# A change to a kernel

A Trainium2 kernel in raw Bass. Each change is traced through the code before it is run; then its result is given, and at the end why.

## The inputs

From the reference program:

~~~python
kernel_name = 'mk_decoder_preln_d2_seqx_r8_99a5a8'
~~~

The reference program's inputs, by name, type and shape:

~~~text
x: float32 [4, 256, 256]
ctx_2048: float32 [4, 256, 256]
itok_BxS_13_99985: int32 [4, 256]
L0_attn_Wqkv: float32 [256, 768]
L0_attn_Wo: float32 [256, 256]
L0_ffn_Wg: float32 [16, 256]
L0_ffn_W1: float32 [16, 176, 256]
L0_ffn_W3: float32 [16, 176, 256]
L0_ffn_W2: float32 [16, 256, 176]
L0_ffn_Ws1: float32 [352, 256]
L0_ffn_Ws3: float32 [352, 256]
L0_ffn_Ws2: float32 [256, 352]
L1_attn_w_qkv: float32 [768, 256]
L1_attn_w_proj: float32 [256, 256]
L1_ffn_w_gate: float32 [1024, 256]
L1_ffn_w_up: float32 [1024, 256]
L1_ffn_w_down: float32 [256, 1024]
L1_ffn_ln_weight: float32 [1024]
~~~

## The kernel

This version passes the check below. Parts that the changes do not touch are left out, as marked.

~~~python
from contextlib import ExitStack
import numpy as np
import concourse.bass as bass
from concourse import mybir
ALU = mybir.AluOpType
ACT = mybir.ActivationFunctionType
AX = mybir.AxisListType
F32 = mybir.dt.float32
F16 = mybir.dt.float16
BF16 = mybir.dt.bfloat16
I32 = mybir.dt.int32
U32 = mybir.dt.uint32
# ... lines 13 to 15 left out
B, S, D = 4, 256, 256
# ... lines 17 to 24 left out
MOE_ROWS = E0 * INTER + SHARED
MOE_TILES = -(-MOE_ROWS // P)
MOE_PAD = MOE_TILES * P
E1, F1 = 4, 256
HASH_TILES = E1 * F1 // P
# ... lines 30 to 71 left out
        self.sem, self.per = sem, per
    def at(self, turn, k):
        return turn * self.per + k
def decoder(nc, x, tok, w0, wg, ctxT, w1, w3, w2, tern, lnw, const, ident16, sel0, sel1, out):
    ctx = ExitStack()
    with ctx:
# ... lines 78 to 216 left out
        ps = ctx.enter_context(nc.psum_tensor("ps", [P, 8, 512], F32))
# ... lines 218 to 231 left out
        d_lnw = sig("d_lnw")
# ... lines 233 to 249 left out
        x_ok = sig("x_ok")
# ... lines 251 to 277 left out
        q_ev = sig("q_ev")
# ... lines 279 to 299 left out
        e_dn = sig("e_dn")
# ... lines 301 to 315 left out
        def head(it):
            b = it % B
            return (b if b < 2 else 3 * b - 3) if it < B else 3 * B + (2 * b - 1 if b else 0)
# ... lines 319 to 329 left out
        def _(sp):
# ... lines 331 to 360 left out
            sp.wait_ge(x_ok.sem, 2 * B + 2)
            sp.dma_start(lnwb[:, :], lnw[None, :].to_broadcast([P, INNER])).then_inc(d_lnw.sem, 16)
# ... lines 363 to 367 left out
        def _(g):
            def rsqrt_ln(ln):
                g.wait_ge(moments.sem, ln + 1)
                g.tensor_tensor(ve[:, :], mv[:, :, 1], half[:, 8:10], ALU.add).then_inc(veps.sem, 1)
                g.wait_ge(veps.sem, ln + 1)
                g.tensor_tensor(rstd[:, :], ve[:, :], half[:, 0:2], ALU.pow).then_inc(rstd_ok.sem, 1)
# ... lines 374 to 384 left out
            g.memset(kst[:, :, :, 48:64], 0.0)
            g.memset(zero16[:, :], 0.0)
            g.memset(mtok[:, :, :, :], 0.0)
            g.memset(ctk[:, :, :], 1.0).then_inc(k_pool.sem, 1)
            g.wait_ge(k_pool.sem, 1)
            for vt in vts:
                g.memset(vt[:, :, :, HD:HD + 1], 1.0).then_inc(k_pool.sem, 1)
            rsqrt_ln(head(0))
            g.wait_ge(c_amax.sem, 1)
            g.partition_all_reduce(cam2[:, :], cam[:, :], P, RMAX).then_inc(c_all.sem, 1)
            g.wait_ge(d_ctx.sem, 16)
            g.tensor_scalar(ch[:, :, :, :], cs[:, :, :, :], 1.0, None, ALU.mult).then_inc(c_hi.sem, 1)
            g.wait_ge(c_hi.sem, 1)
            g.tensor_tensor(cl[:, :, :, :], cs[:, :, :, :], ch[:, :, :, :], ALU.subtract).then_inc(c_lo.sem, 1)
            rsqrt_ln(head(1))
            for b in range(B):
                if b:
                    rsqrt_ln(router(b - 1))
                split_lo(b, 0)
                split_lo(b, 1)
                rsqrt_ln(context(b))
                if b < B - 2:
                    rsqrt_ln(head(b + 2))
                split_lo(b, 2)
            rsqrt_ln(router(B - 1))
            n = 0
            g.wait_ge(abs_ok.sem, B)
            g.wait_ge(cw_ok.sem, B + 1)
            g.partition_all_reduce(aall[:, :], asum[:, :], P, RADD).then_inc(p_step.sem, 1)
            g.wait_ge(p_step.sem, 1)
            g.tensor_tensor(wsc[:, 2:5], aall[:, 2:8:2], aall[:, 3:8:2], ALU.add).then_inc(p_step.sem, 1)
            g.wait_ge(p_step.sem, 2)
            g.tensor_scalar(wms[:, 2:5], wsc[:, 2:5], 1.0 / (INNER * D), 1e-5, ALU.mult, ALU.max)
            g.tensor_scalar(wms[:, 0:1], aall[:, 0:1], 1.0 / (QKV * D), 1e-5, ALU.mult, ALU.max)
            g.tensor_scalar(wms[:, 1:2], aall[:, 1:2], 1.0 / (D * D), 1e-5, ALU.mult, ALU.max).then_inc(p_step.sem, 1)
# ... lines 420 to 425 stand in the diff
                parts = [(0, QKV * KT, 0), (QKV * KT, TERN, 1)] if n == 0 else [(0, TERN, n + 1)]
                w = tstage[:, n % 2, :]
                for a, z, k in parts:
                    g.tensor_scalar(w[:, a:z], w[:, a:z], winv[:, k:k + 1], ROUND, ALU.mult, ALU.add).then_inc(p_step.sem, 1)
                step += len(parts)
                g.wait_ge(p_step.sem, step)
                g.tensor_scalar(w, w, ROUND - 1.0, ROUND + 1.0, ALU.max, ALU.min).then_inc(p_step.sem, 1)
# ... lines 433 to 446 stand in the diff
                    rsqrt_ln(5 * B + b + 1)
                if t >= 2:
                    g.wait_ge(f_q.sem, t - 1)
                for c in range(2):
                    g.wait_ge(f_h.sem, f_h.at(t, c + 1))
                    g.tensor_tensor(fw[:, j, c * 512:(c + 1) * 512], fh[:, j, c * 512:(c + 1) * 512],
                                    lnwb[:, c * 512:(c + 1) * 512], ALU.mult).then_inc(f_w.sem, 1)
                g.wait_ge(f_sq.sem, t + 1)
                g.tensor_tensor(sse[:, j:j + 1], ssq[:, j:j + 1], half[:, 10:11], ALU.add).then_inc(p_step.sem, 1)
                g.wait_ge(p_step.sem, step + t + 1)
                g.tensor_tensor(rms[:, j:j + 1], sse[:, j:j + 1], half[:, 0:1], ALU.pow).then_inc(f_p.sem, 1)
        @block.tensor
        def _(pe):
            def turn32(src, ready, value, bank=7):
                pe.wait_ge(ready, value)
                for kt in range(KT):
                    for j in range(JT):
                        mm = pe.transpose(ps[:, bank, kt * S + j * P:kt * S + (j + 1) * P],
                                          src[:, j, kt * P:(kt + 1) * P], ident)
                mm.then_inc(fT.sem, 1)
            def turn16(turn):
                pe.wait_ge(q_ok.sem, turn + 1)
                for kt in range(KT):
                    for j in range(JT):
                        mm = pe.transpose(bank16(7)[:, kt * S + j * P:kt * S + (j + 1) * P],
                                          qq[:, j, kt * P:(kt + 1) * P], id16[:, :])
                mm.then_inc(q_T.sem, 1)
            def three(out_ap, lh, ll, rh, rl):
                terms = [(lh, rh), (lh, rl), (ll, rh)]
                for n, (a, c) in enumerate(terms):
                    for kt in range(KT):
                        mm = pe.matmul(out_ap, a(kt), c(kt), start=(n == 0 and kt == 0), stop=(n == 2 and kt == KT - 1))
                return mm
            def unit(n):
                first = 8 * (n // 3)
# ... lines 482 to 574 left out
            def first_turn(it):
                if it < B:
                    turn32(y, y_ok.sem, head(it) + 1)
                else:
                    turn16(q_head(it - B))
            def project(it, j):
                if j == 0:
                    pe.wait_ge(f_lo.sem if it < B else q_ev.sem, (head(it) if it < B else q_head(it - B)) + 1)
                else:
                    pe.wait_ge(rope_ok.sem, rope_ok.at(it, 1))
                    pe.wait_ge(v_ok.sem, v_ok.at(it, 1))
                lh = lambda kt: yTh[:, kt, j * P:(j + 1) * P]
                ll = lambda kt: yTl[:, kt, j * P:(j + 1) * P]
                for bank, a, z in ((6, 0, 512), (7, 512, QKV)):
                    if it < B:
                        mm = three(ps[:, bank, 0:z - a], lh, ll, lambda kt: W(w0h, kt, a, z), lambda kt: W(w0l, kt, a, z))
                    else:
                        for kt in range(KT):
                            mm = pe.matmul(ps[:, bank, 0:z - a], lh(kt), wt[:, 0, kt * QKV + a:kt * QKV + z],
                                           start=(kt == 0), stop=(kt == 1))
                mm.then_inc(qkv_ok.sem, 1)
# ... lines 596 to 611 left out
            def phase_a(it, more, router_of=None):
                scores_exp(it, 0)
                if more:
                    if it > B:
                        pe.wait_ge(f_lo.sem, 3 * B + it - B)
                    elif 0 < it < B:
                        pe.wait_ge(x_ok.sem, 2 * it)
                    first_turn(it + 1)
                scores_exp(it, 1)
                if more and it < B:
                    project(it + 1, 0)
# ... lines 623 to 625 left out
                if more and it >= B:
                    project(it + 1, 0)
# ... lines 628 to 635 left out
                if more:
                    project(it + 1, 1)
# ... lines 638 to 657 left out
            def phase_b0(b, more):
# ... lines 659 to 676 left out
                pe.wait_ge(q_ev.sem, b + 1)
# ... lines 678 to 684 left out
            def phase_b1(b, more):
# ... lines 686 to 689 left out
                pe.wait_ge(q_ev.sem, q_output(b) + 1)
# ... lines 691 to 699 left out
            def experts(half_, tiles, first, gate, up, down, sel, weights, sums_read=None, between=()):
                t0 = half_ * 512
# ... lines 702 to 717 left out
                              start=True, stop=True).then_inc(e_c.sem, 1)
                def outer(p, par, done, last):
                    pe.wait_ge(e_lo.sem, done)
                    for j in range(4):
                        for a, c in ((0, 0), (0, 1), (1, 0)):
                            mm = pe.matmul(ps[:, j // 2, (j % 2) * D:(j % 2 + 1) * D],
                                           (hh, hl)[a][:, par, j * P:(j + 1) * P], down(c, p, par),
                                           start=False, stop=last, skip_group_check=True)
                    mm.then_inc(e_dn.sem, 1)
                for par in range(2):
                    products(0, par, first + par - 1 if first else None)
                    if between:
                        between[par]()
                    else:
                        spread(0, par)
                if between:
                    for par in range(2):
                        spread(0, par)
                if sums_read:
                    pe.wait_ge(x_ok.sem, sums_read)
                for k in range(2):
                    pe.matmul(ps[:, k, :], zero16[:, 0:P], zero16[:, :], start=True, stop=False, skip_group_check=True)
                with pe.Fori(1, tiles // 2) as p:
                    for par in range(2):
                        inner(p, par, 2 * p + (first + par - 1))
                        outer(p - 1, par, 2 * p + (first + par - 1), False)
                last = tiles // 2
                if tiles % 2:
                    inner(last, 0, first + tiles - 2)
                for i in range(2 * last - 2, tiles):
                    outer(i // 2, i % 2, first + i + 1, i == tiles - 1)
            pe.wait_ge(d_c.sem, 32)
            W = lambda t, kt, a, z: t[:, kt * QKV + a:kt * QKV + z]
            WO = lambda t, kt: t[:, 1536 + kt * D:1536 + (kt + 1) * D]
            WG = lambda t, kt: t[:, 2048 + kt * E0:2048 + (kt + 1) * E0]
# ... lines 753 to 763 stand in the diff
            pe.wait_ge(k_pool.sem, 3)
            pe.wait_ge(cw_ok.sem, 1)
            for n in range(6):
                scores_max(0, n)
            maxima_turned(0)
            for b in range(B):
                phase_a(b, b < B - 1, b - 1 if b else None)
                phase_b0(b, b < B - 1)
            def last_routed():
                logits(B - 1)
                router_turned(B - 1)
                pe.wait_ge(cw_ok.sem, B + 1)
            pe.wait_ge(wst_lo.sem, 3 * B)
            pe.wait_ge(d_sel0.sem, 16)
            for half_ in range(2):
                experts(half_, MOE_TILES, half_ * MOE_TILES,
                        lambda a, kt, p, par: (wh, wl)[a][0][:, bass.ds(p * 256 + (kt * MOE_PAD + par * P), P)],
                        lambda a, kt, p, par: (wh, wl)[a][1][:, bass.ds(p * 256 + (kt * MOE_PAD + par * P), P)],
                        lambda a, p, par: (wh, wl)[a][2][:, bass.ds(p * 512 + par * D, D)],
                        lambda p, par: sel0s[:, bass.ds(p * 256 + par * P, P)], cT, 2 * B + 1 if half_ else None,
                        () if half_ else (lambda: router_norm_turned(B - 1), last_routed))
            pe.wait_ge(tern_q.sem, 4)
            first_turn(B)
            for j in range(JT):
                project(B, j)
            for u in range(4):
                stack(B, u)
            for n in range(6):
                scores_max(B, n)
            maxima_turned(B)
            for b in range(B):
                phase_a(B + b, b < B - 1)
                phase_b1(b, b < B - 1)
            pe.wait_ge(f_lo.sem, 4 * B)
            cflat = [t[:, :, :, :].rearrange("p e k d -> p (e k d)") for t in (ch, cl)]
            for half_ in range(2):
                experts(half_, HASH_TILES, 2 * MOE_TILES + half_ * HASH_TILES,
                        lambda a, kt, p, par: cflat[a][:, bass.ds(p * 512 + (kt * D + par * P), P)], None,
                        lambda a, p, par: cflat[a][:, bass.ds(p * 512 + par * D, D)],
                        lambda p, par: sel1s[:, bass.ds(p * 256 + par * P, P)], cT1, 3 * B + 3 if half_ else None)
            def gate_up(t):
                b, j = divmod(t, 2)
                pe.wait_ge(q_ev.sem, 3 * B + b + 1)
                for c in range(2):
                    u = 2 * t + c
                    if u >= 3:
                        pe.wait_ge(f_h.sem, u - 2)
                    for w in range(2):
                        for kt in range(KT):
                            mm = pe.matmul(ps[:, 2 * (u % 3) + w, :], fyT[:, b % 2, kt, j * P:(j + 1) * P],
                                           wt[:, 1 + w, kt * INNER + c * 512:kt * INNER + (c + 1) * 512],
                                           start=(kt == 0), stop=(kt == 1))
                        mm.then_inc(f_gu.sem, 1)
            def rounded_turned(b):
                pe.wait_ge(q_ok.sem, 3 * B + b + 1)
                for kt in range(KT):
                    for j in range(JT):
                        mm = pe.transpose(bank16(6)[:, kt * S + j * P:kt * S + (j + 1) * P],
                                          qq[:, j, kt * P:(kt + 1) * P], id16[:, :])
                mm.then_inc(q_T.sem, 1)
            def down(t):
                b, j = divmod(t, 2)
                pe.wait_ge(f_q.sem, t + 1)
                for c in range(8):
                    mm = pe.transpose(bank16(6)[:, c * P:(c + 1) * P], fq[:, j, c * P:(c + 1) * P], id16[:, :])
                mm.then_inc(f_qT.sem, 1)
                if t:
                    pe.wait_ge(f_add.sem, t)
                pe.wait_ge(f_ev.sem, t + 1)
                for c in range(8):
                    mm = pe.matmul(ps[:, 7, 0:D], fqT[:, j, c, :], wt[:, 3, c * D:(c + 1) * D],
                                   start=(c == 0), stop=(c == 7))
                mm.then_inc(f_dn.sem, 1)
            rounded_turned(0)
            gate_up(0)
            for t in range(2 * B):
                if t % 2 and t < 2 * B - 1:
                    rounded_turned(t // 2 + 1)
                if t < 2 * B - 1:
                    gate_up(t + 1)
                if t:
                    down(t - 1)
            down(2 * B - 1)
        @block.scalar
        def _(act):
            first_cols = KT * QKV
            def split_hi(turn, dst, bank=7):
                act.wait_ge(fT.sem, turn + 1)
                act.activation(dst, ps[:, bank, :].rearrange("p (k t) -> p k t", k=KT), ACT.Copy).then_inc(f_hi.sem, 1)
            def quantised(turn):
                act.wait_ge(q_T.sem, turn + 1)
                act.activation(yTh[:, :, :], bank16(7)[:, 0:KT * S].rearrange("p (k t) -> p k t", k=KT),
                               ACT.Copy).then_inc(q_ev.sem, 1)
            def stacks(it, j):
                act.wait_ge(rope_ok.sem, rope_ok.at(it, j + 1))
                q = rr[:, j, 0:D].rearrange("p (h c) -> p h c", h=H)
                k = rr[:, j, D:2 * D].rearrange("p (h c) -> p h c", h=H)
                act.activation(vts[it % 2][:, j, :, 0:HD], ps[:, 7, 0:D].rearrange("p (h c) -> p h c", h=H), ACT.Copy,
                               scale=1.0 if it < B else scal[:, j:j + 1]).then_inc(v_ok.sem, 1)
                for slot in range(2):
                    act.activation(qst[:, j, :, slot * HD:(slot + 1) * HD], q, ACT.Copy)
                    last = act.activation(kst[:, j, :, 2 * slot * HD:(2 * slot + 1) * HD], k, ACT.Copy)
                last.then_inc(qk_hi.sem, 1)
            def turned_queries(it, u):
                act.wait_ge(st_T.sem, st_T.at(it, 2 * u + 1))
                act.activation(qTs[it % 2][:, 4 * u:4 * u + 4, :], bank16(6)[:, :].rearrange("p (a t) -> p a t", a=4),
                               ACT.Copy).then_inc(st_a.sem, 1)
            def maxima_high(it):
                act.wait_ge(mx_ok.sem, mx_ok.at(it, 12))
                for j in range(JT):
                    last = act.activation(mtok[:, j, :, 0:H], nmx[:, j, None, :].to_broadcast([P, 2, H]), ACT.Copy)
                last.then_inc(m_hi.sem, 1)
            def maxima_turned(it):
                act.wait_ge(m_T.sem, m_T.at(it, 1))
                act.activation(mT[:, :], bank16(0, BF16)[:, 0:S], ACT.Copy).then_inc(m_ok.sem, 1)
            def exponentials(it, n):
                act.wait_ge(s_exp.sem, s_exp.at(it, n + 1))
                if n > 3:
# ... lines 882 to 886 left out
            def first_turn(it):
                if it < B:
                    split_hi(head(it), yTh[:, :, :])
# ... lines 890 to 904 left out
                act.activation(wh[n][:, b * W_SLICE:(b + 1) * W_SLICE], stage[:, n, :], ACT.Copy).then_inc(wst_hi.sem, 1)
            def phase_a(it, more, router_of=None):
                exponentials(it, 0)
                if more:
                    first_turn(it + 1)
                exponentials(it, 1)
                if router_of is not None:
                    router_hi(router_of)
                exponentials(it, 2)
                if 0 < it < B:
                    slices(it, 0)
                exponentials(it, 3)
                if router_of is not None:
                    router_exp(router_of)
                if more:
                    stacks(it + 1, 0)
                exponentials(it, 4)
                if more:
                    stacks(it + 1, 1)
                exponentials(it, 5)
                if it == 0:
                    slices(it, 0)
                if more:
                    turned_queries(it + 1, 0)
                    turned_queries(it + 1, 1)
                if it < B:
                    slices(it, 1)
                    slices(it, 2)
            def start(it):
                if it == 0:
                    act.wait_ge(d_wqkv.sem, 16)
                    act.activation(w0h[:, 0:first_cols], w0s[:, 0:first_cols], ACT.Copy).then_inc(w0_hi.sem, 1)
                first_turn(it)
                if it == 0:
                    act.wait_ge(d_w0.sem, 32)
# ... lines 940 to 949 stand in the diff
                maxima_turned(it)
            start(0)
            for b in range(B):
                more = b < B - 1
                phase_a(b, more, b - 1 if b else None)
                split_hi(context(b), yTh[:, :, :])
                if b:
                    router_turned(b - 1)
                quantised(b)
                if more:
                    maxima_high(b + 1)
                    maxima_turned(b + 1)
            router_hi(B - 1)
            router_exp(B - 1)
            router_turned(B - 1)
            def magnitudes(n):
                act.wait_ge(d_abs[n % 2].sem, 16 * (n // 2 + 1))
                if n:
                    act.wait_ge(abs_ok.sem, n)
                w = tstage[:, n % 2, :]
                act.activation(absj[:, 0:1536], w[:, 0:1536], ACT.Abs, accum_out=asum[:, 2 * n:2 * n + 1])
                act.activation(absj[:, 1536:TERN], w[:, 1536:TERN], ACT.Abs,
                               accum_out=asum[:, 2 * n + 1:2 * n + 2]).then_inc(abs_ok.sem, 1)
            def tile(n, par, recycled):
                act.wait_ge(e_a.sem, n + 1)
                act.activation(sil[:, par, :], ps[:, 2 + par, :], ACT.Silu).then_inc(e_sil.sem, 1)
                act.wait_ge(e_hc.sem, n + 1)
                if recycled:
                    act.wait_ge(e_dn.sem, n - 1)
                act.activation(hh[:, par, :], hc[:, par, :], ACT.Copy).then_inc(e_hi.sem, 1)
            def experts(tiles, first, parts=()):
                for par in range(2):
                    tile(first + par, par, first > 0)
                    if par < len(parts):
                        magnitudes(parts[par])
                with act.Fori(1, tiles // 2) as p:
                    for par in range(2):
                        tile(2 * p + (first + par), par, True)
                if tiles % 2:
                    tile(first + tiles - 1, 0, True)
                for part in parts[2:]:
                    magnitudes(part)
            experts(MOE_TILES, 0, range(4))
            experts(MOE_TILES, MOE_TILES)
            start(B)
            for b in range(B):
                more = b < B - 1
                phase_a(B + b, more)
                quantised(q_output(b))
                if more:
                    maxima_high(B + b + 1)
                    maxima_turned(B + b + 1)
                split_hi(3 * B + b, yah[:, :, b * S:(b + 1) * S])
            for half_ in range(2):
                experts(HASH_TILES, 2 * MOE_TILES + half_ * HASH_TILES)
            def rounded_turned(b):
                act.wait_ge(q_T.sem, 3 * B + b + 1)
                act.activation(fyT[:, b % 2, :, :], bank16(6)[:, 0:KT * S].rearrange("p (k t) -> p k t", k=KT),
                               ACT.Copy).then_inc(q_ev.sem, 1)
            def silu(t, c):
                b, j = divmod(t, 2)
                u = 2 * t + c
                act.wait_ge(f_gu.sem, f_gu.at(u, 1))
                act.activation(fs[:, j, c * 512:(c + 1) * 512], ps[:, 2 * (u % 3), :], ACT.Silu,
                               scale=gg[:, b % 2, 0, j:j + 1]).then_inc(f_sil.sem, 1)
            def squares(t):
                j = t % 2
                act.wait_ge(f_h.sem, f_h.at(t, 2))
                act.activation(fsq[:, j, :], fh[:, j, :], ACT.Square, scale=float(INNER) ** -0.5,
                               accum_out=ssq[:, j:j + 1]).then_inc(f_sq.sem, 1)
            def down(t):
                act.wait_ge(f_qT.sem, t + 1)
                act.activation(fqT[:, t % 2, :, :], bank16(6)[:, :].rearrange("p (c t) -> p c t", c=8),
                               ACT.Copy).then_inc(f_ev.sem, 1)
            rounded_turned(0)
            silu(0, 0)
            silu(0, 1)
            for t in range(2 * B):
                more = t < 2 * B - 1
                if t % 2 and more:
                    rounded_turned(t // 2 + 1)
                if more:
                    silu(t + 1, 0)
                squares(t)
                if more:
                    silu(t + 1, 1)
                if t:
                    down(t - 1)
            down(2 * B - 1)
        @block.vector
        def _(dve):
            start, count = [0], [0]
            sites = [0]
            def alone():
                dve.tensor_copy(idle[:, sites[0]:sites[0] + 1], cst[:, 0:1])
                sites[0] += 1
            def link(ins):
                count[0] += 1
                ins.then_inc(v_step.sem, 1)
                dve.wait_ge(v_step.sem, start[0] + count[0])
            TT, TS = dve.tensor_tensor, dve.tensor_scalar
            def to_e4m3(out16, src, e, m):
                for part in range(3):
                    link(to_e4m3_part(out16, src, e, m, part))
                return to_e4m3_part(out16, src, e, m, 3)
            def to_e4m3_part(out16, src, e, m, part):
                if part == 0:
                    return TS(e.bitcast(U32), src.bitcast(U32), 0x7F800000, None, ALU.bitwise_and)
                if part == 1:
                    return TS(m, e, FP8_LEAST, FP8_ROUND, ALU.max, ALU.mult)
                if part == 2:
                    return TT(e, src, m, ALU.add)
                return TT(out16, e, m, ALU.subtract)
            def moments_of(ln, b):
                for j in range(JT):
                    last = dve.bn_stats(st[:, j, :], tile_of(b, j))
                last.then_inc(stats.sem, 1)
                dve.wait_ge(stats.sem, ln + 1)
                for j in range(JT):
                    last = dve.bn_aggr(mv[:, j, :], st[:, j, :])
                last.then_inc(moments.sem, 1)
            def normalised(ln, b, dst=y):
                dve.wait_ge(rstd_ok.sem, ln + 1)
                for j in range(JT):
                    last = TS(dst[:, j, :], tile_of(b, j), mv[:, j, 0:1], rstd[:, j:j + 1], ALU.subtract, ALU.mult)
# ... lines 1075 to 1086 left out
            def token_experts():
                dve.wait_ge(d_sel.sem, 32)
                dve.memset(tge[:, :, 0:1], 1.0)
                dve.memset(tge[:, :, E1:E1 + 1], 0.0)
                link(dve.tensor_copy(tkf[:, :], tki[:, :]))
                for e in range(1, E1):
                    last = TS(tge[:, :, e], tkf[:, :], float(e * (VOCAB // E1)), None, ALU.is_ge)
                link(last)
                TT(toh[:, :, :], tge[:, :, 0:E1], tge[:, :, 1:E1 + 1], ALU.subtract).then_inc(t_ok.sem, 1)
# ... lines 1096 to 1149 left out
            def maxima_low(it):
                dve.wait_ge(m_hi.sem, m_hi.at(it, 1))
                for j in range(JT):
                    last = TT(mtok[:, j, :, H:2 * H], nmx[:, j, None, :].to_broadcast([P, 2, H]), mtok[:, j, :, 0:H], ALU.subtract)
                last.then_inc(m_lo.sem, 1)
# ... lines 1155 to 1165 left out
            def first_norm(it):
                normalised(head(it), it % B)
                if it >= B:
                    int8(y, [(scal[:, :], 0)])
            def first_low(it):
                if it < B:
                    split_lo(head(it), yTl[:, :, :], yTh[:, :, :])
# ... lines 1173 to 1229 left out
            def phase_a(it, more, router_of=None):
# ... lines 1231 to 1233 left out
                if routes:
                    moments_of(router(router_of), router_of)
# ... lines 1236 to 1250 left out
                    context_rounded(0)
                    context_rounded(1)
                if routes:
                    router_groups(router_of)
                if more:
                    queries_keys(it + 1, 1)
                    low_parts(it + 1, 0)
                normal(it, 1)
                if more:
                    low_parts(it + 1, 1)
                if it == 0:
                    context_rounded(2)
                if more:
                    turned_keys(it + 1, 0)
                turned(it, 2)
                if more:
                    turned_keys(it + 1, 1)
                if more and it >= B:
                    maximum(it + 1, 0)
                turned(it, 3)
                normal(it, 2)
                if it == 0:
                    context_rounded(3)
                if more and it >= B:
                    maximum(it + 1, 1)
                normal(it, 3)
                if routes:
                    router_experts(router_of)
                dve.wait_ge(o_ok.sem, o_ok.at(it, 4))
            def next_maxima(it, more, ns):
                for n in ns:
                    if more:
                        maximum(it + 1, n)
            def begin(it):
                if it == 0:
                    dve.wait_ge(d_x.sem, 16)
# ... lines 1287 to 1300 stand in the diff
                    low_parts(it, j)
                for u in range(2):
                    turned_keys(it, u)
                maximum(it, 0)
                moments_of(head(it + 1), 1)
                for n in range(1, 6):
                    maximum(it, n)
                maxima_low(it)
                first_norm(it + 1)
            xj = lambda b: xs[:, bass.ds(2 * b, 2), :]
            blocks = lambda t: t[:, :, :, :].rearrange("p e k (n c) -> p (e k n) c", n=2)
            begin(0)
            dve.wait_ge(d_rest.sem, 16)
            def phase_b0(b, more):
                split_lo(context(b), yTl[:, :, :], yTh[:, :, :])
                next_maxima(b, more, (0, 1))
                dve.wait_ge(att_ok.sem, b + 1)
                TT(xj(b), xj(b), ps[:, 6, :].rearrange("p (j d) -> p j d", j=JT), ALU.add).then_inc(x_ok.sem, 1)
                dve.wait_ge(x_ok.sem, 2 * b + 1)
                moments_of(context(b), b)
                next_maxima(b, more, (2,))
                normalised(context(b), b)
                four = lambda t: t[:, :, :].rearrange("p j (k c) -> p (j k) c", k=KT)
                link(dve.tensor_reduce(am[:, 0:4], four(y), AX.X, ALU.max, apply_absolute_value=True))
                link(TS(sf[:, 0:4], am[:, 0:4], 1e-4, None, ALU.max))
                TS(sd[:, 0:4], sf[:, 0:4], 1.0 / FP8_MAX, None, ALU.mult)
                link(dve.reciprocal(ri[:, 0:4], sf[:, 0:4]))
                link(TS(sc[:, 0:4], ri[:, 0:4], FP8_MAX, None, ALU.mult))
                link(TT(four(qf), four(y), sc[:, 0:4, None].to_broadcast([P, 4, P]), ALU.mult))
                to_e4m3(qq[:, :, :].rearrange("p j d -> p (j d)"), qf[:, :, :].rearrange("p j d -> p (j d)"),
                        rA[:, :], rB[:, :]).then_inc(q_ok.sem, 1)
                if b < B - 2:
                    moments_of(head(b + 2), b + 2)
                next_maxima(b, more, (3, 4, 5))
                for j in range(JT):
                    last = TT(cmb[:, j, :, :], sd[:, 2 * j:2 * j + 2, None].to_broadcast([P, KT, 2]), csw[:, b, :, :], ALU.mult)
                link(last)
                if more:
                    maxima_low(b + 1)
                if b < B - 2:
                    first_norm(b + 2)
                dve.wait_ge(xa_ok.sem, b + 1)
                scaled = rr[:, :, :].rearrange("p j (k n c) -> p (j k n) c", k=KT, n=2)
                link(TT(scaled, ps[:, 6:8, :].rearrange("p j (k n c) -> p (j k n) c", k=KT, n=2),
                        cmb[:, :, :, :].rearrange("p j k n -> p (j k n)")[:, :, None].to_broadcast([P, 8, P]), ALU.mult))
                link(TT(xj(b), xj(b), rr[:, :, 0:D], ALU.add))
                TT(xj(b), xj(b), rr[:, :, D:2 * D], ALU.add).then_inc(x_ok.sem, 1)
                dve.wait_ge(x_ok.sem, 2 * b + 2)
            for b in range(B):
                phase_a(b, b < B - 1, b - 1 if b else None)
                phase_b0(b, b < B - 1)
            moments_of(router(B - 1), B - 1)
            normalised(router(B - 1), B - 1, yr)
            router_low(B - 1)
            router_scores(B - 1)
            router_groups(B - 1)
            router_experts(B - 1)
            def tile(n, par, up):
                dve.wait_ge(e_sil.sem, n + 1)
                if up:
                    dve.wait_ge(e_b.sem, n + 1)
                TT(hb[:, par, :], sil[:, par, :], ps[:, (4 if up else 2) + par, :], ALU.mult).then_inc(e_hb.sem, 1)
                dve.wait_ge(e_hb.sem, n + 1)
                dve.wait_ge(e_c.sem, n + 1)
                TT(hc[:, par, :], hb[:, par, :], ps[:, 6 + par, :], ALU.mult).then_inc(e_hc.sem, 1)
                dve.wait_ge(e_hi.sem, n + 1)
                TT(hl[:, par, :], hc[:, par, :], hh[:, par, :], ALU.subtract).then_inc(e_lo.sem, 1)
            def experts(tiles, first, up, half_):
                for par in range(2):
                    tile(first + par, par, up)
                with dve.Fori(1, tiles // 2) as p:
                    for par in range(2):
                        tile(2 * p + (first + par), par, up)
                if tiles % 2:
                    tile(first + tiles - 1, 0, up)
# ... lines 1376 to 1384 stand in the diff
                it, more = b + B, b < B - 1
                phase_a(it, more)
                int8(o, [(scal[:, :], 1)])
                next_maxima(it, more, (2, 3))
                dve.wait_ge(att_ok.sem, it + 1)
                for j in range(JT):
                    last = dve.scalar_tensor_tensor(tile_of(b, j), ps[:, 6, j * D:(j + 1) * D], scal[:, j:j + 1],
                                                    tile_of(b, j), ALU.mult, ALU.add)
                last.then_inc(x_ok.sem, 1)
# ... lines 1394 to 1411 stand in the diff
            def hidden(t):
                b, j = divmod(t, 2)
                for c in range(2):
                    u = 2 * t + c
                    dve.wait_ge(f_gu.sem, f_gu.at(u, 2))
                    dve.wait_ge(f_sil.sem, u + 1)
                    cols = slice(c * 512, (c + 1) * 512)
                    dve.scalar_tensor_tensor(fh[:, j, cols], ps[:, 2 * (u % 3) + 1, :], gg[:, b % 2, 1, j:j + 1],
                                             fs[:, j, cols], ALU.mult, ALU.mult).then_inc(f_h.sem, 1)
            def largest(t):
                j = t % 2
                dve.wait_ge(f_w.sem, f_w.at(t, 2))
                link(dve.tensor_reduce(ga[:, j:j + 1], fw[:, j, :], AX.X, ALU.max, apply_absolute_value=True))
            def rounded(t):
                j = t % 2
                one = slice(j, j + 1)
                dve.wait_ge(f_p.sem, t + 1)
                link(TS(gb[:, one], ga[:, one], rms[:, one], 1e-5, ALU.mult, ALU.max))
                TS(gf[:, one], gb[:, one], wms[:, 4:5], 1.0 / 127.0, ALU.mult, ALU.mult)
                link(dve.reciprocal(gc[:, one], gb[:, one]))
                link(TS(gd[:, one], gc[:, one], 127.0, rms[:, one], ALU.mult, ALU.mult))
                link(TS(ff[:, j, :], fw[:, j, :], gd[:, one], ROUND, ALU.mult, ALU.add))
                TS(fq[:, j, :], ff[:, j, :], -ROUND, 127.0, ALU.add, ALU.min).then_inc(f_q.sem, 1)
            def added(t):
                b, j = divmod(t, 2)
# ... lines 1437 to 1444 stand in the diff
                if more:
                    moments_of(5 * B + b + 1, b + 1)
                hidden(t)
                if t:
                    largest(t - 1)
                if more:
                    rounded_norm(b + 1)
                if t:
                    rounded(t - 1)
                if t >= 2:
                    added(t - 2)
            largest(2 * B - 1)
            rounded(2 * B - 1)
            added(2 * B - 2)
            added(2 * B - 1)
def kernel(x, ctx_2048, itok_BxS_13_99985, L0_attn_Wqkv, L0_attn_Wo, L0_ffn_Wg, L0_ffn_W1, L0_ffn_W3, L0_ffn_W2,
           L0_ffn_Ws1, L0_ffn_Ws3, L0_ffn_Ws2, L1_attn_w_qkv, L1_attn_w_proj, L1_ffn_w_gate, L1_ffn_w_up,
           L1_ffn_w_down, L1_ffn_ln_weight):
    import concourse.bacc as _bacc
    from concourse.bass_utils import run_bass_kernel_spmd as _run
    def rows(w):
        w = np.asarray(w)
        return np.ascontiguousarray(w.reshape(-1, P, w.shape[1]).transpose(1, 0, 2).reshape(P, -1))
    def padded(w):
        w = np.concatenate([np.asarray(a) for a in w])
        return np.concatenate([w, np.zeros((MOE_PAD - MOE_ROWS, w.shape[1]), w.dtype)])
    ctx = np.asarray(ctx_2048)
    w1 = padded([np.asarray(L0_ffn_W1).reshape(E0 * INTER, D), L0_ffn_Ws1])
    w3 = padded([np.asarray(L0_ffn_W3).reshape(E0 * INTER, D), L0_ffn_Ws3])
    w2 = padded([np.asarray(L0_ffn_W2).transpose(0, 2, 1).reshape(E0 * INTER, D), np.asarray(L0_ffn_Ws2).T])
    sel0, sel1 = selections()
    arrays = {
        "x": np.asarray(x),
        "tok": np.ascontiguousarray(np.asarray(itok_BxS_13_99985).reshape(2 * B, P).T),
        "w0": np.concatenate([rows(L0_attn_Wqkv), rows(L0_attn_Wo)], axis=1),
# ... lines 1480 to 1495 left out
~~~

## The check

Each version is built for the chip and then run in the instruction-level simulator with its race detector on. The run must end, and the outputs must be finite and agree with the reference within bounds. A version can fail by a data race, a semaphore race, a deadlock, NaN or inf, wrong values, a read of memory that it has not written, or a refusal by the build. The simulator fills memory that was never written with NaN and refuses most reads of bytes that still belong to an earlier tile. The race detector takes semaphore waits and drains, with what follows from them, as order. Queue order serves between TensorE's matmuls and transposes, except in the row-tile case below; on another engine it does not order a compute instruction's write after an earlier compute instruction's read, whatever the distance. It also counts as data races, when nothing orders them, two engines on one PSUM bank and 32-partition quadrant, reads included; two matmuls from different row tiles of one tiling mode into one bank and quadrant; and two Pool instructions in which different Q7 cores both read or both write the same 16 partitions, the cores being counted from each operand's start partition. A wait on an engine's compute instruction covers its earlier compute instructions. Most reads of SBUF or PSUM bytes last written under another tensor's name are refused, padding included.

## Change 1, to the kernel above

~~~diff
--- before.py
+++ after.py
@@ -420,6 +420,7 @@
             g.wait_ge(p_step.sem, 3)
             g.tensor_tensor(winv[:, :], wms[:, :], half[:, 2:7], ALU.pow).then_inc(p_step.sem, 1)
             g.wait_ge(p_step.sem, 4)
+            rsqrt_ln(head(B))
             step = 4
             for n in range(4):
                 g.wait_ge(d_ts[n % 2].sem, 16 * (n // 2 + 1))
@@ -433,14 +434,13 @@
                 step += 1
                 g.wait_ge(p_step.sem, step)
                 g.tensor_scalar(wt[:, n, :], w, -ROUND, None, ALU.add).then_inc(tern_q.sem, 1)
-            rsqrt_ln(head(B))
             rsqrt_ln(head(B + 1))
             for b in range(B):
                 rsqrt_ln(tail(b))
                 if b < B - 2:
                     rsqrt_ln(head(B + b + 2))
+            rsqrt_ln(5 * B)
             g.wait_ge(d_lnw.sem, 16)
-            rsqrt_ln(5 * B)
             for t in range(2 * B):
                 b, j = divmod(t, 2)
                 if j == 0 and b < B - 1:
@@ -753,11 +753,11 @@
             first_turn(0)
             pe.wait_ge(w0_lo.sem, 1)
             project(0, 0)
+            project(0, 1)
             pe.wait_ge(t_ok.sem, 1)
             for n in range(2 * B):
                 mm = pe.transpose(bank16(5)[0:E1, n * P:(n + 1) * P], toh[:, n, :], id16[:, :])
             mm.then_inc(t_T.sem, 1)
-            project(0, 1)
             for u in range(4):
                 stack(0, u)
             pe.wait_ge(k_dve.sem, 1)
@@ -940,10 +940,10 @@
                     act.activation(w0h[:, first_cols:], w0s[:, first_cols:], ACT.Copy).then_inc(w0_hi.sem, 1)
                     act.wait_ge(k_pool.sem, 3)
                 stacks(it, 0)
+                stacks(it, 1)
                 if it == 0:
                     act.wait_ge(t_T.sem, 1)
                     act.activation(cT1[:, :], bank16(5)[0:E1, 0:T], ACT.Copy).then_inc(cw_ok.sem, 1)
-                stacks(it, 1)
                 for u in range(2):
                     turned_queries(it, u)
                 maxima_high(it)
@@ -1287,14 +1287,11 @@
                     moments_of(0, 0)
                     constants_made()
                     normalised(0, 0)
-                    token_experts()
                     first_weights_low(0)
-                else:
-                    moments_of(head(it), 0)
-                    first_norm(it)
                 first_low(it)
                 queries_keys(it, 0)
                 if it == 0:
+                    token_experts()
                     context_amax()
                 queries_keys(it, 1)
                 for j in range(JT):
@@ -1376,9 +1373,12 @@
                 dve.wait_ge(e_dn.sem, first + tiles)
                 xh = xs[:, 4 * half_:4 * half_ + 4, :].rearrange("p n d -> p (n d)")
                 TT(xh, xh, ps[:, 0:2, :].rearrange("p a c -> p (a c)"), ALU.add).then_inc(x_ok.sem, 1)
-            for half_ in range(2):
-                experts(MOE_TILES, half_ * MOE_TILES, True, half_)
+            experts(MOE_TILES, 0, True, 0)
+            dve.wait_ge(x_ok.sem, 2 * B + 1)
+            moments_of(head(B), 0)
             dve.wait_ge(p_step.sem, 4)
+            first_norm(B)
+            experts(MOE_TILES, MOE_TILES, True, 1)
             dve.wait_ge(x_ok.sem, 2 * B + 2)
             begin(B)
             for b in range(B):
@@ -1394,18 +1394,15 @@
                 next_maxima(it, more, (4, 5))
                 dve.wait_ge(x_ok.sem, b + (2 * B + 3))
                 moments_of(tail(b), b)
+                if more:
+                    maxima_low(it + 1)
                 normalised(tail(b), b, yr)
                 if b < B - 2:
                     moments_of(head(it + 2), b + 2)
-                if more:
-                    maxima_low(it + 1)
                 if b < B - 2:
                     first_norm(it + 2)
                 split_lo(3 * B + b, yal[:, :, b * S:(b + 1) * S], yah[:, :, b * S:(b + 1) * S])
-            for half_ in range(2):
-                experts(HASH_TILES, 2 * MOE_TILES + half_ * HASH_TILES, False, half_)
-            dve.wait_ge(d_lnw.sem, 16)
-            dve.wait_ge(x_ok.sem, 3 * B + 4)
+            experts(HASH_TILES, 2 * MOE_TILES, False, 0)
             def rounded_norm(b):
                 normalised(5 * B + b, b)
                 int8(y, [(gg[:, b % 2, 0, :], 2), (gg[:, b % 2, 1, :], 3)])
@@ -1437,8 +1434,11 @@
                 dve.wait_ge(f_dn.sem, t + 1)
                 dve.scalar_tensor_tensor(tile_of(b, j), ps[:, 7, 0:D], gf[:, j:j + 1], tile_of(b, j),
                                          ALU.mult, ALU.add).then_inc(f_add.sem, 1)
+            dve.wait_ge(x_ok.sem, 3 * B + 3)
             moments_of(5 * B, 0)
             rounded_norm(0)
+            experts(HASH_TILES, 2 * MOE_TILES + HASH_TILES, False, 1)
+            dve.wait_ge(x_ok.sem, 3 * B + 4)
             for t in range(2 * B):
                 b, j = divmod(t, 2)
                 more = j == 0 and b < B - 1
~~~

### Trace

1. The diff, hunk by hunk.
   - Pool: `rsqrt_ln(head(B))` moves ahead of the ternary loop; `rsqrt_ln(5 * B)` moves ahead of `g.wait_ge(d_lnw.sem, 16)`. Semaphores: moments, veps, rstd_ok, d_lnw.
   - PE: `project(0, 1)` moves ahead of the `t_ok` wait and the toh transposes into bank 5. Banks 5, 6, 7.
   - ACT: `stacks(it, 1)` moves ahead of the `t_T` wait and the cT1 copy.
   - DVE `begin`: `token_experts()` moves after `queries_keys(0, 0)`; the layer-1 moments and `first_norm` leave `begin`.
   - DVE: the MoE halves are split, with `moments_of(head(B), 0)` and `first_norm(B)` between them. Touches xs, st, mv, y, scal, qq.
   - DVE layer-1 loop: `maxima_low(it + 1)` moves before `normalised(tail(b), ...)`; the hash halves are split and the `d_lnw` wait goes.
   - DVE end: x_ok 3B+3, `moments_of(5 * B, 0)` and `rounded_norm(0)` before hash half 1, then x_ok 3B+4.

2. Pool order of norm turns. With B = 4, `head` gives 0, 1, 3, 6 for layer 0, and then 12, 13, 15, 17. Layer 0 ends with `router(3)`, the remaining slot, 11. Pool now serves 12 before the ternary loop, then 13, then the tails and heads, then 20. DVE produces 12 between the MoE halves, 13 in `begin(B)`, then tail and head alternately, then 20. Both sides keep the same order, so each `ln + 1` threshold means the same turn. `rsqrt_ln` increments veps and rstd_ok only, so `step = 4` and later `p_step` values hold.

3. Can the new Pool wait and the new DVE waits form a cycle?
   - DVE after half 0 waits x_ok 9, which its own TT gives (8 from layer 0, plus 1). `moments_of(12)` raises moments to 13. DVE then waits p_step 4.
   - Pool reaches p_step 4 after `abs_ok` reaches 4 and `cw_ok` reaches 5. The four `abs_ok` come from `experts(MOE_TILES, 0, range(4))` on ACT, parts 0 and 1 after the first tiles, 2 and 3 after half 0.
   - Of PE and DVE, ACT half 0 needs only the half-0 tiles. Pool then waits moments 13, already raised, and gives rstd_ok 13, which `normalised` takes.
   - PE half 1 waits x_ok 9 in `sums_read`; nothing in half 0 needs tern_q. The unseen SP loads feed d_abs, which ACT already consumed at this point. No cycle appears.

4. Data of `moments_of(head(B), 0)`. Half 0 adds into `xs[:, 0:4]`, that is batches 0 and 1. Norm 12 reads batch 0, rows 0 and 1. The x_ok 9 wait covers the write. Half 1 writes rows 4 to 7, disjoint. Batch 1 is read in `begin(B)` after x_ok 10.

5. Write-after-read on DVE, where queue order is not enough.
   - st: the previous `bn_aggr` reads are covered, since `normalised(router(3))` waited rstd_ok, which follows moments.
   - mv: `bn_aggr` writes follow `dve.wait_ge(stats.sem, ln + 1)`, whose increment comes from a later DVE instruction than the earlier normalise reads.
   - rstd and ve on Pool: the moments wait covers earlier DVE reads, and the earlier rstd_ok lies in that chain.
   - y: its last readers are the context-3 rounding, linked, and PE work that fed `att_ok` and `xa_ok`.
   - qq: transposed for context 3 before `xa_ok`, which DVE waited.
   These close.

6. Does `first_norm(B)` need anything from the ternary loop? It reads wms column 0 and fills scal. `wms` is complete by p_step 3, and p_step 4 is awaited before it. The int8 body is left out; its scratch is reached only after the stats wait, and `absj` work on ACT ended before abs_ok 4. PE reads qq only after `tern_q` 4 and q_ok, so the early result simply waits. The remaining `begin(B)` calls read qkv produced after that.

7. The start of layer 0. PE: `project(0,0)`, then `project(0,1)` waits rope_ok and v_ok of the first half. DVE gives rope in `queries_keys(0,0)` with no need of t_ok; ACT gives v_ok in `stacks(0,0)`. DVE then runs `token_experts`, giving t_ok, and `queries_keys(0,1)` uses the second projection. PE writes bank 5 and gives t_T. ACT `stacks(0,1)` waits rope_ok 2, then t_T, then copies cT1. No cycle.

8. Suspicion: the copy of bank 5 now runs after `qk_hi` 2, so could `stack(0, u)` touch bank 5 while ACT reads it? The `stack` body is left out. `turned_queries` evacuates `bank16(6)`, and the same stacks run during later exponentials. PE keeps `pe.wait_ge(cw_ok.sem, 1)` before `scores_max(0, n)`, which guards the score banks. No printed line puts a stack in bank 5. Is id16 needed earlier? The moved projection uses W and yT only, and the transposes stay behind t_ok.

9. `token_experts` and its missing links: between `normalised(0,0)` and `first_weights_low` nothing printed writes a name that normalise reads. Its own writes are first writes, ordered by its two links; toh is guarded by t_ok. v_step counts follow the program order of the trace, so the shift leaves them consistent.

10. `maxima_low(it + 1)` earlier. It waits m_hi, given by ACT `maxima_high`, which follows `quantised(q_output(b))` and mx_ok of all twelve. DVE already issued `int8(o, ...)` and `next_maxima` through (4, 5), so neither waits on the tail normalise. Pool's rstd for the tail runs independently. PE gets m_lo sooner.

11. Hash split. x_ok counts: 10, then 11 to 14 for attention, 15 after half 0, 16 after half 1. `moments_of(20, 0)` reads batch 0, covered by 15. Pool serves 20 before d_lnw. PE half 1 waits x_ok 15, and `rounded_norm(0)` needs no PE work; its q_ok is consumed by `rounded_turned(0)` after both halves. Norm 21 reads batch 1; batches 2 and 3 come after x_ok 16. qq's previous PE reads precede `att_ok` of the last batch.

12. The dropped DVE `d_lnw` wait: lnwb is read only by Pool in the printed lines, in the `fw` product, after Pool's own wait of 16. That closes the read.

13. Forecast: no fault follows from the printed lines. The riskiest new access is `first_norm(B)` between the halves, closed by x_ok 2B+1, p_step 4 and rstd_ok 13. A residual doubt lies in the unseen `stack` and `int8` bodies. The version should pass.

Verdict before the run: it passes the check (chance of passing: 83 in 100).

### Result

The version failed with a data race.

~~~text
PsumBankConflict: PSUM bank conflict (core 0): PE WRITE(ps) and the earlier DVE READ(ps) both use PSUM bank 0, partitions 0-31, and nothing orders them: the earlier instruction is DVE instruction #951 and engine PE is only synchronized with DVE instructions through #950.
Prior Instruction I-5968 : DVE TensorTensor wait:S[e_dn]>=66 out=[dt.float32@xs_49_set+1024:[[2048, 128], [1, 1024]]] in=[dt.float32@xs_49_set+1024:[[2048, 128], [1, 1024]], dt.float32@ps_set:[[4096, 128], [1, 1024]]] op=AluOpType.add  update:S[x_ok]++1
Current Instruction I-3571 :  PE Matmult wait:S[q_ev]>=13 out=[dt.float32@ps_set:[[4096, 128], [1, 512]]] in=[dt.float16@wt_60_set+2048:[[8192, 128], [1, 512]], dt.float16@fyT_174_set:[[1024, 128], [1, 128]]] start_tensor_calc=True stop_tensor_calc=False tile_size=(128, 128) tile_position=(0, 0) 
~~~

## Trying a fix

The prior access is the DVE `TT` that closes hash half 1: it waits `e_dn` 66, reads banks 0 and 1 of `ps` and raises `x_ok` to 16. The current one is the first matmul of `gate_up(0)`, which waits `q_ev` 13 and writes bank 0. PE knows DVE only through #950, one short of #951, because its last `outer` waits `e_lo`, given before that read. Formerly `rounded_norm(0)` followed `x_ok` 3B+4, so `q_ok` 13, then `q_T` and `q_ev`, carried the read to PE. Moving `rounded_norm(0)` before half 1 broke this chain. PE must wait for `x_ok` 3B+4 itself; before `rounded_turned(0)`, `q_T` passes the old order to ACT too. The MoE split needs no twin: `project(B, 1)` waits `rope_ok`, given after DVE's `x_ok` 2B+2 wait.

~~~diff
--- before.py
+++ after.py
@@ -835,4 +835,5 @@
                                    start=(c == 0), stop=(c == 7))
                 mm.then_inc(f_dn.sem, 1)
+            pe.wait_ge(x_ok.sem, 3 * B + 4)
             rounded_turned(0)
             gate_up(0)
~~~

The count is 8 from layer 0, two MoE sums, four attention sums and two hash sums: 16, which equals 3B+4. The closing `TT` needs only `e_dn` 66, already issued by PE before the new wait, so no cycle arises. Bank 0 is then free, and ACT inherits the same order through `q_T`. What remains is a later fault hidden behind this one, such as an alias that the dropped DVE `d_lnw` wait protected; that seems unlikely. Chance of passing: 87 in 100.

The patched version passed the check.

The run confirms that the one wait clears the conflict; the patched version was not run on a chip. It cures the fault and keeps every move of the change. Banks 0 and 1 need the wait only ahead of `gate_up(0)`; placed ahead of `rounded_turned(0)`, it also gives up a possible overlap of the bank 6 transposes with the closing add. The passing run shows no harm from the dropped `d_lnw` wait. That the MoE split needs no such wait rests in part on left-out lines, since the increment of `rope_ok` is not printed; the passing run agrees with it.

## Why change 1 failed

The rule is the check's: two engines on one PSUM bank and quadrant need order, reads included. Before the change, `rounded_norm(0)` stood after the closing add on the DVE, so that its `q_ok` also covered the add and protected the otherwise unguarded start of `gate_up(0)`. The Trainium skill's PSUM page says that such an overlap raises `PSUM_COLLISION` and returns wrong reads; the matmuls could also overwrite sums not yet read. A chip is open to harm if they overlap (not run).

The trace in hindsight. Step 11 stopped short at a true statement: "`rounded_norm(0)` needs no PE work; its q_ok is consumed by `rounded_turned(0)` after both halves." It checked that the early result could wait on PE's queue, but not whether finishing both halves on PE covered the DVE too. PE's part of half 1 ends with `outer` raising `e_dn`; the DVE's closing add starts only then.

The printed code showed it: `gate_up` waits `q_ev` and has no `f_h` wait for `u < 3`, then writes `ps[:, 2 * (u % 3) + w, :]`, which at `u = 0` is banks 0 and 1. No step visited that write. The `x_ok` counts, 15 and 16, were right, but 16 was awaited only on the DVE.

Step 13 therefore named the wrong access as the riskiest, and its "no fault follows from the printed lines" did not hold.

To carry over. When a producer's work is moved ahead of another block on its engine, list what its semaphore used to imply about that block. For each consumer of that semaphore, check that every later access that conflicts with one of the block's is still ordered with it by some chain of waits. In PSUM, any access by another engine to the same bank and quadrant conflicts, reads included.
